# A change to a kernel

A Trainium2 kernel in Tile. Each change is traced through the code before it is run; then its result is given, and at the end why.

## The inputs

From the reference program:

~~~python
kernel_name = 'mk_hybrid_d2_jaxref_r8_1fa5bc'
~~~

The reference program's inputs, by name, type and shape:

~~~text
L0_attn_a_x: float32 [32, 256, 128]
L0_attn_a_ln_gamma: float32 [128]
L0_attn_a_ln_beta: float32 [128]
L0_attn_a_in_w_f: float32 [512, 128]
L0_attn_a_conv_w_f: float32 [256, 1, 4]
L0_attn_a_conv_b_f: float32 [256]
L0_attn_a_xp_w_f: float32 [40, 256]
L0_attn_a_dtp_w_f: float32 [256, 8]
L0_attn_a_dtp_b_f: float32 [256]
L0_attn_a_A_log_f: float32 [256, 16]
L0_attn_a_D_f: float32 [256]
L0_attn_a_out_w_f: float32 [128, 256]
L0_attn_a_in_w_b: float32 [512, 128]
L0_attn_a_conv_w_b: float32 [256, 1, 4]
L0_attn_a_conv_b_b: float32 [256]
L0_attn_a_xp_w_b: float32 [40, 256]
L0_attn_a_dtp_w_b: float32 [256, 8]
L0_attn_a_dtp_b_b: float32 [256]
L0_attn_a_A_log_b: float32 [256, 16]
L0_attn_a_D_b: float32 [256]
L0_attn_a_out_w_b: float32 [128, 256]
L0_attn_a_proj_w: float32 [128, 256]
L0_attn_a_proj_b: float32 [128]
L0_attn_b_A: float32 [128, 128]
L0_attn_b_B: float32 [128, 128]
L0_attn_b_C: float32 [128, 128]
L0_attn_b_gamma: float32 [128]
L0_attn_b_beta: float32 [128]
L0_ffn_dw_kernel: float32 [128, 1, 3]
L0_ffn_dw_bias: float32 [128]
L0_ffn_pw_w: float32 [128, 128]
L0_ffn_pw_b: float32 [128]
L0_ffn_router_w: float32 [8, 128]
L0_ffn_router_b: float32 [8]
L0_ffn_expert_w: float32 [8, 128, 128]
L0_ffn_expert_b: float32 [8, 128]
L0_ffn_out_w: float32 [128, 128]
L0_ffn_out_b: float32 [128]
L0_ffn_norm_w: float32 [128]
L0_ffn_ff_down_w: float32 [32, 128]
L0_ffn_ff_down_b: float32 [32]
L0_ffn_ff_up_w: float32 [128, 32]
L0_ffn_ff_up_b: float32 [128]
L1_attn_a_qkv_w: float32 [128, 384]
L1_attn_a_qkv_b: float32 [384]
L1_attn_a_rq_w: float32 [128, 32]
L1_attn_a_rq_b: float32 [32]
L1_attn_a_rkv_w: float32 [128, 64]
L1_attn_a_rkv_b: float32 [64]
L1_attn_a_rout_w: float32 [32, 128]
L1_attn_a_rout_b: float32 [128]
L1_attn_a_out_w: float32 [128, 128]
L1_attn_a_out_b: float32 [128]
L1_attn_a_gl_w: float32 [8, 1]
L1_attn_a_gr_w: float32 [8, 1]
L1_attn_b_Wq: float32 [128, 128]
L1_attn_b_Wk: float32 [128, 128]
L1_attn_b_Wv: float32 [128, 128]
L1_attn_b_Wo: float32 [128, 128]
L1_ffn_ln_gamma: float32 [128]
L1_ffn_ln_beta: float32 [128]
L1_ffn_router_w: float32 [128, 8]
L1_ffn_gate_up_w: float32 [8, 128, 1024]
L1_ffn_down_w: float32 [8, 512, 128]
L1_ffn_shared_gate_up_w: float32 [128, 256]
L1_ffn_shared_down_w: float32 [128, 128]
~~~

## The kernel

This version passes the check below. Parts that the changes do not touch are left out, as marked.

~~~python
from contextlib import ExitStack, nullcontext
from typing import Any, NamedTuple
import ml_dtypes
import numpy as np
import concourse.bacc as bacc
import concourse.bass as bass
import concourse.tile as tile
from concourse import mybir
from concourse._compat import with_exitstack
from concourse.bass_utils import run_bass_kernel_spmd
F32 = mybir.dt.float32
BF16 = mybir.dt.bfloat16
I32 = mybir.dt.int32
U32 = mybir.dt.uint32
AF = mybir.ActivationFunctionType
ALU = mybir.AluOpType
AX = mybir.AxisListType
PSUM = bass.MemoryType.PSUM
P = 128
B, L = 32, 256
NT = B * L
CH = 512
NCH = NT // CH
DI, DS, DTR, DCONV = 256, 16, 8, 4
E = 8
H, HD = 16, 8
LH, NLAT = 4, 64
FF = 512
ROWS = NT
BLK = 256
NBLK = 2 * NT // BLK + E - 1
FILL = 30 * 3 * P
SPARE = -(-(E * ROWS + (E - 1) * BLK) // FILL) * FILL
RW = P + 2
NEG = -1.0e30
SCALE = float(1.0 / np.sqrt(HD))
# ... lines 37 to 42 left out
    def __init__(self):
        self.parts, self.at, self.n = [], {}, 0
    def add(self, name, a):
        a = np.asarray(a)
        a = a.reshape(a.shape[0], -1)
        self.parts.append(a)
        self.at[name] = (self.n, a.shape[0], a.shape[1])
        self.n += a.shape[1]
    def array(self, rows):
        out = np.zeros((rows, self.n), np.float32)
        for (start, r, w), a in zip(self.at.values(), self.parts):
            out[:r, start : start + w] = a
        return out
    def view(self, t, name):
        start, r, w = self.at[name]
        return t[0:r, start : start + w]
def halves(v):
    v = np.asarray(v)
    return np.moveaxis(v.reshape(2, P, *v.shape[1:]), 0, 1)
def col(v):
    return np.asarray(v).reshape(-1, 1)
def spaced(w, x):
    w = np.asarray(w)
    out = np.zeros((w.shape[0], 8, 16), np.float32)
    out[:, :, :HD] = w.reshape(w.shape[0], 2, 8, HD)[:, x]
    return out.reshape(w.shape[0], P)
def pack_inputs(i):
    mam, com, att, row, taps = (Packed() for _ in range(5))
    turn = np.arange(DI).reshape(2, 32, 4).transpose(0, 2, 1).reshape(DI)
# ... lines 72 to 155 left out
def shape_constants():
# ... lines 157 to 163 left out
    c1.add("rev", np.tile(np.arange(E, 0, -1, dtype=np.float32), (P, 4)))
# ... lines 165 to 177 left out
    c1.add("region", np.tile(np.arange(E, dtype=np.float32) * ROWS, (P, 1)))
# ... lines 179 to 192 left out
    half = HD // 2
    inv = np.float32(10000.0) ** (-np.arange(half, dtype=np.float32) * np.float32(2.0) / np.float32(HD))
    ang = (np.arange(L, dtype=np.float32)[:, None] * inv[None]).astype(np.float32)
    at = (feat % HD) // 2
# ... lines 197 to 205 left out
    def add_mask(allowed, reps):
        return np.tile(np.where(allowed, 0.0, NEG), (1, reps))
    q1 = q + P
    first = (k < q)[:, :P]
# ... lines 210 to 224 left out
def hybrid_kernel(ctx: ExitStack, tc, x_d, out_d, d, packs):
    nc = tc.nc
    mam, com, att, row, tap, cst, cst1 = (packs[k] for k in ("mam", "com", "att", "row", "tap", "cst", "cst1"))
    keep = ctx.enter_context(tc.tile_pool(name="keep", bufs=1))
    xs = [keep.tile([P, CH], F32, name=f"x{c}") for c in range(NCH)]
    cst_t = keep.tile([P, cst.n], F32, name="cst_t")
    row_t = keep.tile([P, row.n], F32, name="row_t")
    nc.sync.dma_start(cst_t, d["cst"])
    for c in range(NCH):
        nc.sync.dma_start(xs[c], x_d[:, c * CH : (c + 1) * CH])
    nc.scalar.dma_start(row_t, d["row"].partition_broadcast(P))
    late_t = {}
    def K(name):
        return cst.view(cst_t, name) if name in cst.at else cst1.view(late_t["cst1"], name)
    def W(name):
        return com.view(late_t["com"], name) if name in com.at else att.view(late_t["att"], name)
    def R(name):
        s, _, w = row.at[name]
        return row_t[:, s : s + w]
    ident = K("ident")
    def two(ap):
        return ap.rearrange("p (b t) -> p b t", b=2)
    def spread(pool, ps, sq, eps):
        vps = ps.tile([P, CH], F32, tag="m", name="vps")
        for t in range(4):
            nc.tensor.matmul(vps[:, t : t + 1], sq[:, t * P : (t + 1) * P], K("mean"), start=True, stop=True)
        var = pool.tile([P, 4], F32, tag="ln_var", name="var")
        nc.vector.tensor_scalar_add(var, vps[:, 0:4], eps)
        rstd = pool.tile([P, 4], F32, tag="ln_rstd", name="rstd")
# ... lines 254 to 256 left out
        rb = ps.tile([P, CH], F32, tag="m", name="rb")
        for t in range(4):
            nc.tensor.transpose(rb[:, t * P : (t + 1) * P], rstd[:, t : t + 1].to_broadcast([P, P]), ident)
        return rb
    def norm(pool, ps, src, bufs):
        cps = ps.tile([P, CH], F32, tag="m", name="cps")
        nc.tensor.matmul(cps, K("center"), src, start=True, stop=True)
        sq = pool.tile([P, CH], F32, tag="ln_sq", name="sq", bufs=bufs)
        nc.scalar.activation(sq, cps, AF.Square)
        xc = pool.tile([P, CH], F32, tag="ln_xc", name="xc", bufs=bufs)
        nc.scalar.copy(xc, cps)
        yield
        rb = yield from spread(pool, ps, sq, 1e-5)
        return xc, rb
    def pipeline(make, every, count=NCH, beside=None, newest=False):
        active, c, n = [], 0, 0
        while c < count or active:
            if c < count and n % every == 0:
                active.append(make(c))
                c += 1
            n += 1
            for g in active[::-1] if newest else list(active):
                if next(g, "end") == "end":
                    active.remove(g)
                if beside:
                    beside()
    with ExitStack() as ph:
        wp = ph.enter_context(tc.tile_pool(name="mw", bufs=1))
        mam_t = wp.tile([P, mam.n], F32, name="mam_t")
        nc.scalar.dma_start(mam_t, d["mam"])
        def M(name):
            return mam.view(mam_t, name)
        wconv, wout, A, skip = {}, {}, {}, {}
        with tc.tile_pool(name="mtap", bufs=1) as tp, tc.tile_pool(name="mprep", bufs=2, space=PSUM) as pp:
            tap_t = tp.tile([P, tap.n], F32, name="tap_t")
            nc.scalar.dma_start(tap_t, d["tap"].partition_broadcast(P))
            for k, s in enumerate("fb"):
                wconv[s] = wp.tile([P, DCONV, DI], F32, name="wconv" + s)
# ... lines 295 to 298 left out
                ea = tp.tile([P, 32], F32, name="ea" + s)
                nc.scalar.activation(ea, M("A_log" + s), AF.Exp)
                A[s] = wp.tile([P, 32], F32, name="A" + s)
                nc.vector.tensor_scalar_mul(A[s], ea, -1.0)
                wout[s] = wp.tile([P, 2, P], F32, name="wout" + s)
                skip[s] = wp.tile([P, 2, P], F32, name="skip" + s)
                pw = M("proj").rearrange("p (h o) -> p h o", h=2)[:, k, :]
                for h in range(2):
                    wps = pp.tile([P, CH], F32, tag="w", name="wps")
                    nc.tensor.matmul(wps[:, 0:P], M("out" + s)[:, h * P : (h + 1) * P], pw, start=True, stop=True)
                    nc.vector.tensor_copy(wout[s][:, h, :], wps[:, 0:P])
                    nc.vector.tensor_scalar_mul(skip[s][:, h, :], M("turn"), M("D" + s)[:, h : h + 1])
        PAD = DCONV - 1
        NX = DTR + 2 * DS + 1
        p2 = ph.enter_context(tc.tile_pool(name="m2", bufs=2))
        ps = ph.enter_context(tc.tile_pool(name="mps", bufs=2, space=PSUM))
        dram = ph.enter_context(tc.tile_pool(name="mdram", bufs=2, space=bass.MemoryType.DRAM))
        xpad = [wp.tile([P, 2, L + 2 * PAD], F32, name=f"xpad{k}") for k in range(2)]
# ... lines 317 to 319 left out
        ones = wp.tile([1, CH], F32, name="ones")
        nc.gpsimd.memset(ones, 1.0)
        outs, turn, scan = {}, [0], [None]
        def behind_scans():
            return tc.issue_after(scan[0].ins) if scan[0] else nullcontext()
        dAs = [ps.tile([P, 2, CH], F32, name=f"dA{k}", bufs=1) for k in range(2)]
        nought = wp.tile([P, 4, 1], F32, name="nought")
        nc.gpsimd.memset(nought, 0.0)
        def firsts(dA):
            return dA.rearrange("p k (b t) -> p (k b) t", b=2)[:, :, 0:1]
        nc.vector.memset(firsts(dAs[1]), 0.0)
        def rows_of(ap, at, dims, n_rows):
            return bass.AP(ap.tensor, ap.offset + at * CH, [[a * CH, n] for a, n in dims] + [[1, n_rows * CH]])
        def unit(k):
            c, s = k // 2, "fb"[k % 2]
            x, xnp = xs[c], xpad[c % 2]
            def pair():
                return ps.tile([P, 2, CH], F32, tag="m", name="m", bufs=1)
            def both(tag, bufs):
                return p2.tile([P, 2, CH], F32, tag=tag, name=tag, bufs=bufs)
            if s == "f":
                m = pair()
                nc.tensor.matmul(m[:, 0, :], K("center"), x, start=True, stop=True)
                sq = p2.tile([P, CH], F32, tag="ln_sq", name="sq", bufs=1)
                nc.scalar.activation(sq, m[:, 0, :], AF.Square)
                xc = p2.tile([P, CH], F32, tag="ln_xc", name="xc", bufs=1)
# ... lines 346 to 351 left out
                var = p2.tile([P, 8], F32, tag="ln_var", name="var")
                with behind_scans():
                    nc.vector.tensor_scalar_add(var[:, 0:4], vps[:, 0:4], 1e-5)
                    nc.vector.tensor_scalar(var[:, 4:8], vps[:, 0:4], 1.0 + 1e-5, 1e-10, ALU.mult, ALU.add)
                rstd = p2.tile([P, 8], F32, tag="ln_rstd", name="rstd")
                nc.gpsimd.tensor_tensor(rstd, var, K("mhalf"), ALU.pow)
# ... lines 358 to 360 left out
                for n in range(2):
                    for t in range(4):
                        nc.tensor.transpose(
                            m[:, n, t * P : (t + 1) * P],
                            rstd[:, 4 * n + t : 4 * n + t + 1].to_broadcast([P, P]),
                            ident,
                        )
                yield
                xin = p2.tile([P, CH], F32, tag="xin", name="xin", bufs=1)
# ... lines 370 to 372 left out
                xg = p2.tile([P, CH], F32, tag="ln_sq", name="xg", bufs=1)
                nc.vector.scalar_tensor_tensor(xg, xc, M("g"), m[:, 1, :], ALU.mult, ALU.mult)
                nc.scalar.activation(xnp[:, :, PAD : PAD + L], two(xg), AF.Identity, bias=M("b"))
                yield
            else:
                for _ in range(5):
                    yield
            m = pair()
            for h in range(2):
                for j in range(DCONV):
                    at = j if s == "f" else 2 * PAD - j
                    nc.tensor.matmul(
                        m[:, h, :],
                        wconv[s][:, j, h * P : (h + 1) * P],
                        xnp[:, :, at : at + L],
                        start=(j == 0),
                        stop=False,
                    )
                nc.tensor.matmul(
                    m[:, h, :], M("conv_b" + s)[:, h * P : (h + 1) * P], ones, start=False, stop=True
                )
                yield
# ... lines 395 to 399 left out
            for h in range(2):
                nc.tensor.matmul(m[0:NX, 0, :], xp[:, h, :], act[:, h, :], start=(h == 0), stop=(h == 1))
            xdbl = p2.tile([NX, CH], F32, tag="xdbl", name="xdbl")
            nc.scalar.activation(xdbl, m[0:NX, 0, :], AF.Identity, bias=M("one_row"))
            xdbl_d = dram.tile([2 * DS, CH], F32, tag="xdbl_d", name="xdbl_d")
            nc.sync.dma_start(xdbl_d, xdbl[DTR : DTR + 2 * DS, :])
            yield
            delta, du = both("delta", 1), both("du", 1)
            m = pair()
            for h in range(2):
                nc.tensor.matmul(m[:, h, :], M("dtp" + s)[:, h * P : (h + 1) * P], xdbl, start=True, stop=True)
            nc.scalar.activation(du, m, AF.Relu)
            nc.scalar.activation(delta, m, AF.Abs)
# ... lines 413 to 428 left out
            for n, t in (("delta", delta), ("du", du)):
                wide_d[n] = dram.tile([DI, CH], F32, tag=n + "_d", name=n + "_d")
# ... lines 431 to 442 left out
            nc.scalar.activation(gate, m, AF.Silu)
            bc = {}
            for n, at in (("B", 0), ("C", DS)):
                bc[n] = p2.tile([P, 4, CH], F32, tag="bc" + n, name="bc" + n)
                nc.sync.dma_start(
                    bc[n].rearrange("p g t -> p (g t)"), rows_of(xdbl_d, at, ((0, 32), (4, 4)), 4)
                )
            for _ in range(4):
                yield
            def load(h):
                out = []
                for n in ("delta", "du"):
                    t = p2.tile([P, 4, CH], F32, tag="wide" + n, name="wide" + n)
                    nc.sync.dma_start(
                        t.rearrange("p k t -> p (k t)"), rows_of(wide_d[n], h * P, ((4, 32), (0, 4)), 4)
                    )
                    out.append(t)
                return out
            wide = [load(0)]
            for _ in range(6):
                yield
            due, yps = [], {}
            def sum_up(i, prods):
                h, first = i // 8, i % 8 == 0
                if first:
                    yps[h] = ps.tile([P, CH], F32, tag="y", name="yps")
                    nc.tensor.matmul(
                        yps[h], skip[s][:, h, :], act[:, h, :], start=True, stop=False, skip_group_check=True
                    )
                for k in range(2):
                    at = 64 * (i % 2) + 32 * k
                    nc.tensor.matmul(
                        yps[h][at : at + 32, :],
                        K("states"),
                        prods[:, k, :],
                        start=False,
                        stop=(i % 8 > 5),
                        skip_group_check=True,
                        tile_position=(0, at),
                    )
            def gated(h):
                yg = p2.tile([P, CH], F32, tag=f"yg{s}{h}", name="yg", bufs=1)
                with behind_scans():
                    nc.vector.tensor_mul(yg, yps[h], gate[:, h, :])
                outs[s, h] = yg
            for i in range(19):
                if i < 16:
                    h, g, half = i // 8, i // 2 % 4, i % 2
                    if i == 2:
                        wide.append(load(1))
                    dw, duw = wide[h]
                    dA = dAs[i % 2]
                    if i % 4 != 1:
                        nc.scalar.copy(firsts(dA), nought)
                    for k in range(2):
                        at = 2 * i + k
                        steps = dw[:, 2 * half + k, :]
                        a = dA[:, k, :] if s == "f" else dA[:, 1 - k, :]
                        steps = steps if s == "f" else steps[:, ::-1]
                        nc.scalar.activation(
                            two(a)[:, :, 1:L], two(steps)[:, :, 1:L], AF.Exp, scale=A[s][:, at : at + 1]
                        )
                    dBu = p2.tile([P, 2, CH], F32, tag="dBu", name="dBu", bufs=4)
                    nc.gpsimd.tensor_mul(
                        dBu, duw[:, 2 * half : 2 * half + 2, :], bc["B"][:, g, :].unsqueeze(1).to_broadcast([P, 2, CH])
                    )
                    weights = bc["C"][:, g, :].unsqueeze(1).to_broadcast([P, 2, CH])
                    hs = dBu if i % 4 == 3 else dA
                    def flat(t, back=s == "b"):
                        t = t.rearrange("p k t -> p (k t)")
                        return t[:, ::-1] if back else t
                    out = flat(hs) if i % 4 == 3 else flat(hs, False)
                    scan[0] = nc.vector.tensor_tensor_scan(out, flat(dA, False), flat(dBu), 0.0, ALU.mult, ALU.add)
                    if i % 4 == 3:
                        prods = dBu
                        due.append((i + 1, lambda t=dBu, w=weights: nc.gpsimd.tensor_mul(t, t, w)))
                    else:
                        states = dA if s == "f" else dA[:, ::-1, ::-1]
                        prods = p2.tile([P, 2, CH], F32, tag="prod", name="pr", bufs=3)
                        nc.vector.tensor_mul(prods, states, weights)
                    due.append((i + 2, lambda i=i, t=prods: sum_up(i, t)))
                    if i % 8 == 7:
# ... lines 525 to 535 left out
        pipeline(unit, 16, 2 * NCH)
    late = ctx.enter_context(tc.tile_pool(name="late", bufs=1))
    routes = ctx.enter_context(tc.tile_pool(name="routes", bufs=1))
    rows_pool = ctx.enter_context(tc.tile_pool(name="rows", bufs=1, space=bass.MemoryType.DRAM))
    rows_in = [rows_pool.tile([SPARE, RW], F32, name=f"rows_in{n}") for n in range(2)]
    rows_out = rows_pool.tile([1 + 2 * NT + NBLK * BLK, P], F32, name="rows_out")
    late_t["cst1"] = late.tile([P, cst1.n], F32, name="cst1_t")
    late_t["att"] = late.tile([P, att.n], F32, name="att_t")
    mask_t = late.tile([P, d["masks"].shape[1]], BF16, name="mask_t")
# ... lines 545 to 548 left out
    ep = early.enter_context(tc.tile_pool(name="early", bufs=1))
    late_t["com"] = ep.tile([P, com.n], F32, name="com_t")
    nc.scalar.dma_start(late_t["com"], d["com"])
    n = SPARE // 30
    zero = ep.tile([P, n // P // 3 * RW], F32, name="zero")
    nc.gpsimd.memset(zero, 0.0)
    unfilled = [r[k * n : (k + 1) * n, :] for r in rows_in for k in range(30)]
    def fill(count):
        for part in unfilled[:count]:
            nc.sync.dma_start(
                part.rearrange("(p j r) f -> p j (r f)", p=P, j=3),
                zero.unsqueeze(1).to_broadcast([P, 3, n // P // 3 * RW]),
            )
        del unfilled[:count]
    identb = mask_t[:, 0:P]
    pwf = late.tile([P, 3, P], F32, name="pwf")
    pwb = late.tile([P, 1], F32, name="pwb")
    rqbs = late.tile([32, 1], F32, name="rqbs")
    with tc.tile_pool(name="prep", bufs=1, space=PSUM) as pp:
        for j in range(3):
            nc.vector.tensor_scalar_mul(pwf[:, j, :], W("pw"), W("dw")[:, j : j + 1])
        bps = pp.tile([P, CH], F32, name="bps")
        nc.tensor.matmul(bps[:, 0:1], W("pw"), W("dw_b"), start=True, stop=True)
        nc.vector.tensor_add(pwb, bps[:, 0:1], W("pw_b"))
    nc.vector.tensor_scalar_mul(rqbs, W("rq_b"), SCALE)
    def l0_ffn(c, pool, ps, pads):
        x, xp = xs[c], pads[c % len(pads)]
        def tile(tag, bufs=3, rows=P):
            return pool.tile([rows, CH], F32, tag=tag, name=tag, bufs=bufs)
        def new(tag, shape=(P, 4, E)):
            return pool.tile(list(shape), F32, tag="rt_" + tag, name="rt_" + tag)
        def wide(ap):
            return ap.unsqueeze(2).to_broadcast([P, 4, E])
        def bank(tag="m"):
            return ps.tile([P, CH], F32, tag=tag, name=tag)
# ... lines 584 to 601 left out
        nc.vector.tensor_add(
            lg,
            lps[:, 0 : 4 * E].rearrange("p (t e) -> p t e", t=4),
            R("rt0_b").unsqueeze(1).to_broadcast([P, 4, E]),
        )
        def best(v, tag):
            top = new("top" + tag, (P, 4))
            nc.vector.tensor_reduce(top, v, AX.X, ALU.max)
            eq = new("eq" + tag)
            nc.vector.tensor_tensor(eq, v, wide(top), ALU.is_equal)
            nc.vector.tensor_mul(eq, eq, rev)
            first = new("first" + tag, (P, 4))
            nc.vector.tensor_reduce(first, eq, AX.X, ALU.max)
            one = new("one" + tag)
            nc.vector.tensor_tensor(one, eq, wide(first), ALU.is_equal)
            return top, one
        top1, one1 = best(lg, "1")
        yield
        rest = new("rest")
        nc.vector.scalar_tensor_tensor(rest, one1, -3.0e38, lg, ALU.mult, ALU.add)
        top2, one2 = best(rest, "2")
        gap = new("gap", (P, 4))
# ... lines 624 to 627 left out
        w1, w2 = new("w1", (P, 4)), new("w2", (P, 4))
        nc.vector.tensor_scalar(w1, th, -0.5, 0.5, ALU.mult, ALU.add)
        nc.vector.tensor_scalar(w2, th, 0.5, 0.5, ALU.mult, ALU.add)
        nc.vector.tensor_mul(one1, one1, wide(w1))
        nc.vector.tensor_mul(one2, one2, wide(w2))
# ... lines 633 to 637 left out
        for e in range(E):
# ... lines 639 to 643 left out
            for t in range(4):
                nc.tensor.transpose(wps[:, t * P : (t + 1) * P], rw[:, t, e : e + 1].to_broadcast([P, P]), ident)
            if e == 0:
                nc.vector.tensor_mul(comb, ye, wps)
# ... lines 648 to 674 left out
    def padded(pool, n):
        out = [pool.tile([P, 2, L + 2], F32, name=f"xp{k}") for k in range(n)]
        for t in out:
            nc.gpsimd.memset(t[:, :, 0:2], 0.0)
        return out
    NG = 2
    GB, GC = B // NG, NCH // NG
    class Recurrence:
        def __init__(self, pool, g):
            self.g = g
            self.xin = pool.tile([P, GB, L], F32, name=f"xin{g}")
            self.hs = pool.tile([P, L, GB], F32, name=f"hs{g}")
        def enter(self, c, pool, ps):
            at = 2 * (c % GC)
            xc, rb = yield from norm(pool, ps, xs[c], 2)
            nc.vector.tensor_mul(self.xin[:, at : at + 2, :], two(xc), two(rb))
            yield
        def chain(self, ps):
            n = CH // GB
            for t in range(L):
                j = t % n
                if j == 0:
                    hps = ps.tile([P, n, GB], F32, tag=f"h{self.g}", name="hps", bufs=1)
# ... lines 698 to 711 left out
        def leave(self, c, pool, ps):
            at = 2 * (c % GC)
            yps = ps.tile([P, CH], F32, tag="m", name="yps")
# ... lines 715 to 717 left out
            o = pool.tile([P, CH], F32, tag="ro", name="o", bufs=2)
# ... lines 719 to 725 left out
        def __init__(self, rate):
            self.rate, self.due, self.chains = rate, 0.0, []
        def begin(self, chain):
            self.chains.append(chain)
        def step(self):
            chain = self.chains.pop(0)
            if next(chain, "end") != "end":
                self.chains.append(chain)
                return True
            return False
        def __call__(self):
            self.due = min(self.due + self.rate, 2.0)
            while self.chains and self.due >= 1.0:
                self.due -= 1.0
                self.step()
        def end(self, chain):
            while chain in self.chains:
                self.step()
    def first_layer():
        with ExitStack() as ph:
            p1 = ph.enter_context(tc.tile_pool(name="l1", bufs=1))
            p2 = ph.enter_context(tc.tile_pool(name="l2", bufs=2))
            ps = ph.enter_context(tc.tile_pool(name="lps", bufs=6, space=PSUM))
# ... lines 749 to 753 left out
            def before(c):
                g = c // GC
                yield from l0_ffn(c, p2, ps, pads)
                yield from groups[g].enter(c, p2, ps)
                done.add(c)
                if done >= set(range(g * GC, (g + 1) * GC)):
                    beside.begin(chains[g])
            def behind(c):
                if c == GC:
                    beside.end(chains[1])
                yield from groups[c // GC].leave(c, p2, ps)
                yield from l0_ffn(c, p2, ps, pads)
# ... lines 766 to 768 left out
    T = 4
    def rows(r):
        return slice(32 * r, 32 * r + 32)
    def add_mask(o, m):
        nc.tensor.matmul(o, identb, m, start=True, stop=False, skip_group_check=True)
    def keep_where(e, n, base, sign):
        nc.gpsimd.affine_select(
            e, e, [[0, n], [sign, P]], ALU.is_gt, 0.0, base=base, channel_multiplier=-sign
        )
    def by_parity(pool, src, tag, bufs):
        t = pool.tile([P, 2, CH], F32, tag=tag, name=tag, bufs=bufs)
        for j in range(2):
            nc.vector.tensor_scalar_mul(t[:, j, :], src, K("par")[:, j : j + 1])
        return t
    def attend(pools, qT, kT, kb, values, nms, masks, out):
        p2, p3, ps = pools
        m_q0, m_q1 = masks.first, masks.second
        def banks():
            return [ps.tile([P, CH], F32, tag="st", name="st", bufs=5) for r in range(T)]
# ... lines 788 to 838 left out
        for x in range(2):
            nt = ps.tile([P, CH], F32, tag="m", name="nt")
# ... lines 841 to 844 left out
            qn = p2.tile([P, CH], F32, tag="qn", name="qn", bufs=1)
# ... lines 846 to 854 left out
        def later_keys(x):
            e1 = p3.tile([P, T, 2, 2, P], F32, tag="e1", name="e1")
# ... lines 857 to 872 left out
        def earlier_keys(x, b):
            k0, cut = slice(b * L, b * L + P), slice(b * L, (b + 1) * L)
            e0 = p3.tile([P, T, 2, L], F32, tag="e0", name="e0")
# ... lines 876 to 902 left out
        def finish(x, av, e0, e1):
            weigh(av, x, 1, e0, e1)
            t = p2.tile([P, CH], F32, tag=f"avs{x}", name=f"avs{x}", bufs=1)
            nc.scalar.copy(t, av)
            avs.append(t)
        last = None
        for x in range(2):
# ... lines 910 to 919 left out
            av = ps.tile([P, CH], F32, tag="av", name="av", bufs=1)
# ... lines 921 to 926 left out
        dps = ps.tile([P, CH], F32, tag="m", name="dps")
        for x in range(2):
            nc.tensor.matmul(dps, K(f"den{x}"), avs[x], start=(x == 0), stop=(x == 1))
        rden = p2.tile([P, CH], F32, tag="rden", name="rden", bufs=1)
# ... lines 931 to 933 left out
        ops = ps.tile([P, CH], F32, tag="m", name="ops")
# ... lines 935 to 938 left out
    def attention_buffers(pool):
        vbs, nms = [], []
        for n in range(8):
            v = pool.tile([P, H, 32], F32, name=f"vb{n}")
# ... lines 943 to 947 left out
        for n in range(4):
            m = pool.tile([P, 2 * P], F32, name=f"nm{n}")
            nc.gpsimd.memset(m, 0.0)
            nms.append(m)
        def of(c):
            k = 4 * (c % 2)
            return [vbs[k : k + 2], vbs[k + 2 : k + 4]], [nms[0:2], nms[2:4]]
        return of
    def project_values(ps, src, weight, bias, vb):
        for j in range(2):
            vps = ps.tile([P, CH], F32, tag="m", name="vps")
            nc.tensor.matmul(vps[:, 0:P], src[:, j * P : (j + 1) * P], weight, start=True, stop=True)
            flat = vb[j].rearrange("p h f -> p (h f)")
            diag = bass.AP(flat.tensor, flat.offset, [list(flat.ap[0]), [64, 8], [48, 2], [1, HD]])
            v3 = vps[:, 0:P].rearrange("p (g i f) -> p g i f", g=8, i=2)
            if bias is None:
                nc.vector.tensor_copy(diag, v3)
            else:
                nc.vector.tensor_add(diag, v3, bias.rearrange("p (g i f) -> p g i f", g=8, i=2))
# ... lines 967 to 970 left out
    def l1_ffn(n_ffn):
        taken = routes.tile([P, E], F32, name=f"taken{n_ffn}")
# ... lines 973 to 975 left out
        def apart(i, group, reason):
            tc.declare_no_dep(i.ins, group=group, reason=reason)
            tc.add_to_no_dep_group(group, i.ins)
            written[group].append(i)
        def after_all(i, group):
            data = mybir.DependencyInfo(mybir.DependencyClass.Sync, mybir.DependencyReason.DATA)
            for w in written[group]:
                tc.add_manual_dep(i.ins, w.ins.name, data, reason="it reads what any of them wrote")
        def swiglu(g_ps, u_ps, s, hh):
            nc.vector.tensor_scalar(s, g_ps, -10.0, 10.0, ALU.max, ALU.min)
            nc.scalar.activation(s, s, AF.Silu)
            nc.vector.tensor_mul(hh, s, u_ps)
        def send(c, pool, ps):
            x = xs[c]
            def new(tag, shape=(P, 4, E)):
                return pool.tile(list(shape), F32, tag="rt_" + tag, name="rt_" + tag, bufs=1)
            def wide(ap):
                return ap.unsqueeze(2).to_broadcast([P, 4, E])
            rev = K("rev").rearrange("p (t e) -> p t e", t=4)
            def best(v, tag):
                top = new("top" + tag, (P, 4))
                nc.vector.tensor_reduce(top, v, AX.X, ALU.max)
                eq = new("eq" + tag)
                nc.vector.tensor_tensor(eq, v, wide(top), ALU.is_equal)
                nc.vector.tensor_mul(eq, eq, rev)
                first = new("first" + tag, (P, 4))
                nc.vector.tensor_reduce(first, eq, AX.X, ALU.max)
                one = new("one" + tag)
                nc.vector.tensor_tensor(one, eq, wide(first), ALU.is_equal)
                return top, one
            cps = ps.tile([P, CH], F32, tag="m", name="cps")
            nc.tensor.matmul(cps, K("center"), x, start=True, stop=True)
            sq = pool.tile([P, CH], F32, tag="rt_a", name="sq", bufs=1)
            nc.scalar.activation(sq, cps, AF.Square)
            xc = pool.tile([P, CH], F32, tag="rt_b", name="xc", bufs=1)
            nc.scalar.copy(xc, cps)
            yield
            vps = ps.tile([P, CH], F32, tag="m", name="vps")
# ... lines 1014 to 1021 left out
            rb = ps.tile([P, CH], F32, tag="m", name="rb")
            for t in range(4):
                nc.tensor.transpose(rb[:, t * P : (t + 1) * P], rstd[:, t : t + 1].to_broadcast([P, P]), ident)
            xn = pool.tile([P, CH], F32, tag="rt_a", name="xn", bufs=1)
# ... lines 1026 to 1028 left out
            lps = ps.tile([P, CH], F32, tag="m", name="lps")
# ... lines 1030 to 1035 left out
            tps = ps.tile([P, 4, P], F32, tag="m", name="tps")
            for t in range(4):
                nc.tensor.transpose(tps[:, t, :], xn[:, t * P : (t + 1) * P], ident)
            xt = pool.tile([P, 4, 2, RW], F32, tag="rt_b", name="xt", bufs=1)
# ... lines 1040 to 1044 left out
            g_ps = ps.tile([P, CH], F32, tag="m", name="g_ps")
            nc.tensor.matmul(g_ps, W("sgu")[:, 0:P], xn, start=True, stop=True)
            u_ps = ps.tile([P, CH], F32, tag="m", name="u_ps")
            nc.tensor.matmul(u_ps, W("sgu")[:, P : 2 * P], xn, start=True, stop=True)
            hh = pool.tile([P, CH], F32, tag="rt_s", name="hh", bufs=1)
# ... lines 1050 to 1052 left out
            acc = ps.tile([P, CH], F32, tag="m", name="acc")
# ... lines 1054 to 1071 left out
            nps = ps.tile([P, CH], F32, tag="m", name="nps")
# ... lines 1073 to 1082 left out
            slot = pool.tile([P, 8], U32, tag="rt_slot", name="slot", bufs=1)
# ... lines 1084 to 1095 left out
        def blocks():
            with ExitStack() as ph:
                p1 = ph.enter_context(tc.tile_pool(name="g1", bufs=1))
                p2 = ph.enter_context(tc.tile_pool(name="g2", bufs=2))
                p3 = ph.enter_context(tc.tile_pool(name="g3", bufs=3))
                ps = ph.enter_context(tc.tile_pool(name="gps", bufs=2, space=PSUM))
                def line(name, n):
                    return p1.tile([1, n], F32, name=name)
# ... lines 1104 to 1106 left out
                def table(rows, cols):
                    return big[:, 0 : rows * cols].rearrange("p (a b) -> p a b", a=rows)
                def down(ap, cols):
                    return ap.unsqueeze(2).to_broadcast([1, ap.shape[1], cols])
                def across(ap, rows):
                    return ap.unsqueeze(1).to_broadcast([1, rows, ap.shape[1]])
# ... lines 1113 to 1125 left out
                first = p1.tile([1, NBLK], I32, name="first")
                nc.vector.scalar_tensor_tensor(done, eb, float(ROWS), done, ALU.mult, ALU.add)
                nc.vector.tensor_copy(first, done)
                which = p1.tile([1, NBLK], I32, name="which")
# ... lines 1130 to 1132 left out
                BT = BLK // P
                def block(n):
# ... lines 1135 to 1137 left out
                    gu = p3.tile([P, 2 * FF], F32, tag="gu", name="gu", bufs=4)
                    nc.sync.dma_start(gu.unsqueeze(1), d["gu"][bass.ds(e, 1), :, :].rearrange("e p f -> p e f"))
                    dn = p3.tile([P, FF // P, P], F32, tag="dn", name="dn", bufs=6)
# ... lines 1141 to 1144 left out
                    xr = p3.tile([P, BT, RW], F32, tag="xr", name="xr", bufs=6)
# ... lines 1146 to 1149 left out
                    xps = ps.tile([P, BT, P], F32, tag="m", name="xps")
                    for t in range(BT):
                        nc.tensor.transpose(xps[:, t, :], xr[:, t, 0:P], ident)
                    xb = p2.tile([P, BLK], F32, tag="xb", name="xb", bufs=3)
                    nc.scalar.copy(xb, xps.rearrange("p t q -> p (t q)"))
                    to = p2.tile([P, BT], F32, tag="to", name="to", bufs=8)
                    nowhere = K("nowhere")[:, BT * n : BT * (n + 1)]
                    nc.vector.scalar_tensor_tensor(to, xr[:, :, P + 1], 0.0, nowhere, ALU.is_equal, ALU.mult)
                    goes = p2.tile([P, BT], U32, tag="goes", name="goes", bufs=8)
# ... lines 1159 to 1161 left out
                    hh = p2.tile([P, FF // P, BLK], F32, tag="hh", name="hh", bufs=3)
                    for k in range(0, FF // P, 2):
                        banks = []
                        for n_gu in range(2):
                            o = ps.tile([P, 2, BLK], F32, tag="gu"[n_gu], name="gu"[n_gu] + "_ps")
# ... lines 1167 to 1170 left out
                        s = p3.tile([P, 2, BLK], F32, tag="s", name="s")
# ... lines 1172 to 1174 left out
                    yps = ps.tile([P, BT, P], F32, tag="y", name="yps")
# ... lines 1176 to 1184 left out
                    y = p2.tile([P, BT, P], F32, tag="y", name="y", bufs=4)
# ... lines 1186 to 1193 left out
        def fetch(c, pool, ps, wait):
            x = xs[c]
            ys = pool.tile([P, 4, 2, P], F32, tag="ys", name="ys")
# ... lines 1197 to 1203 left out
            tps = ps.tile([P, CH], F32, tag="m", name="tps")
# ... lines 1205 to 1209 left out
    def l1_attn_a(send):
        with ExitStack() as ph:
            p1 = ph.enter_context(tc.tile_pool(name="a1", bufs=1))
            p2 = ph.enter_context(tc.tile_pool(name="a2", bufs=2))
            p3 = ph.enter_context(tc.tile_pool(name="a3", bufs=2))
            ps = ph.enter_context(tc.tile_pool(name="aps", bufs=2, space=PSUM))
            buffers = attention_buffers(p1)
            bq, bk = p1.tile([P, 2], F32, name="bq"), p1.tile([P, 2], F32, name="bk")
# ... lines 1218 to 1220 left out
            def latents(xin, lat):
                pool4 = p2.tile([P, 2 * NLAT], F32, tag="pool4", name="pool4")
                nc.vector.tensor_reduce(pool4, xin.rearrange("p (l f) -> p l f", f=4), AX.X, ALU.add)
                pool8 = p2.tile([P, 2, 2, NLAT], F32, tag="pool8", name="pool8")
# ... lines 1225 to 1227 left out
                rps = ps.tile([P, CH], F32, tag="m", name="rps")
                nc.tensor.matmul(rps[0:32, :], W("rq"), xin, start=True, stop=True)
                rq = p2.tile([32, CH], F32, tag="rq", name="rq", bufs=1)
                nc.scalar.activation(rq, rps[0:32, :], AF.Identity, bias=rqbs, scale=SCALE)
                yield
                kps = ps.tile([P, CH], F32, tag="m", name="kps")
                nc.tensor.matmul(kps[0:32, 0 : 2 * NLAT], W("rkv")[:, 0:32], pool4, start=True, stop=True)
                rk = p2.tile([32, 2 * NLAT], F32, tag="rk", name="rk")
                nc.scalar.activation(rk, kps[0:32, 0 : 2 * NLAT], AF.Identity, bias=W("rk_b"), scale=0.25)
                rkbs, rvbs = [], []
                for b in range(2):
                    rkb = p2.tile([32, LH, NLAT], F32, tag="rkb", name="rkb")
# ... lines 1240 to 1246 left out
                for b in range(2):
                    vps = ps.tile([P, CH], F32, tag="m", name="vps")
# ... lines 1249 to 1255 left out
                    rv = p2.tile([P, 32], F32, tag="rv", name="rv")
                    nc.vector.scalar_tensor_tensor(rv, vps[:, 0:32], 0.25, R("rv_b"), ALU.mult, ALU.add)
                    rvb = p2.tile([P, 2, 32], F32, tag="rvb", name="rvb")
# ... lines 1259 to 1265 left out
                def spread(ap):
                    return ap.unsqueeze(2).to_broadcast([P, 2 * LH, NLAT])
                prs, pts = [], []
                for b in range(2):
                    sps = ps.tile([P, CH], F32, tag="m", name="sps")
# ... lines 1271 to 1280 left out
                    nmax = p2.tile([P, 2 * LH], F32, tag="lnmax", name="nmax")
                    nc.vector.tensor_reduce(nmax, s3, AX.X, ALU.max, negate=True)
                    pr = p2.tile([P, 2 * LH, NLAT], F32, tag="lpr", name="pr")
# ... lines 1284 to 1287 left out
                for b in range(2):
                    pr = prs[b]
                    den = p2.tile([P, 2 * LH], F32, tag="lden", name="den")
# ... lines 1291 to 1294 left out
                for b in range(2):
                    tps = ps.tile([P, 2, L], F32, tag="m", name="tps")
# ... lines 1297 to 1304 left out
                    pt = p2.tile([P, 2, L], F32, tag="lpt", name="pt")
# ... lines 1306 to 1308 left out
                lps = ps.tile([P, CH], F32, tag="m", name="lps")
# ... lines 1310 to 1321 left out
            def chunk(c):
                x = xs[c]
                xin = p2.tile([P, CH], F32, tag="xin", name="xin", bufs=2)
# ... lines 1325 to 1328 left out
                for y in range(2):
                    for n, full, bias in (("q", qT, bq), ("k", kT, bk)):
                        pps = ps.tile([P, CH], F32, tag="m", name="pps")
                        nc.tensor.matmul(pps, W(f"a{n}{y}"), xin, start=True, stop=True)
                        t = p2.tile([P, CH], F32, tag=f"{n}T{y}", name=f"{n}T{y}", bufs=2 if n == "q" else 3)
# ... lines 1334 to 1340 left out
                local = p2.tile([P, CH], F32, tag="local", name="local", bufs=1)
                lat = p2.tile([32, CH], F32, tag="lat", name="lat", bufs=1)
                side = latents(xin, lat)
                vbs, nms = buffers(c)
                def values(b):
                    project_values(ps, xin[:, b * L : (b + 1) * L], W("wv"), R("bv"), vbs[b])
                    return vbs[b]
# ... lines 1348 to 1354 left out
                rps = ps.tile([P, CH], F32, tag="m", name="rps")
                nc.tensor.matmul(rps, W("rout"), lat, start=True, stop=True)
                rem = p2.tile([P, CH], F32, tag="rem", name="rem", bufs=1)
                nc.scalar.activation(rem, rps, AF.Identity, bias=W("rout_b"))
                yield
                gps = ps.tile([P, CH], F32, tag="m", name="gps")
                nc.tensor.matmul(gps, W("gl"), local, start=True, stop=False)
                nc.tensor.matmul(gps, W("gr"), rem, start=False, stop=True)
                gt = p2.tile([P, CH], F32, tag="rden", name="gt", bufs=1)
# ... lines 1364 to 1370 left out
                ops = ps.tile([P, CH], F32, tag="m", name="ops")
# ... lines 1372 to 1376 left out
    def l1_attn_b(fetch, send):
        with ExitStack() as ph:
            p1 = ph.enter_context(tc.tile_pool(name="c1", bufs=1))
            p2 = ph.enter_context(tc.tile_pool(name="c2", bufs=2))
            p3 = ph.enter_context(tc.tile_pool(name="c3", bufs=2))
            ps = ph.enter_context(tc.tile_pool(name="cps", bufs=2, space=PSUM))
            buffers = attention_buffers(p1)
            def chunk(c):
                x = xs[c]
                yield from fetch(c, p2, ps, 4)
                xin = p2.tile([P, CH], F32, tag="xin", name="xin", bufs=2)
# ... lines 1388 to 1391 left out
                for y in range(2):
                    for n in "qk":
                        t = p2.tile([P, CH], F32, tag=f"rot{n}{y}", name=f"rot{n}{y}", bufs=2 if n == "q" else 3)
                        u = p2.tile([P, CH], F32, tag="rot2", name="u")
                        for w, tab, dst in ((f"W{n}{y}", "cos" + n, t), (f"W{n}s{y}", "sin" + n, u)):
                            rps = ps.tile([P, CH], F32, tag="m", name="rps")
# ... lines 1398 to 1406 left out
                o = p2.tile([P, CH], F32, tag="o", name="o")
                vbs, nms = buffers(c)
                def values(b):
                    project_values(ps, xin[:, b * L : (b + 1) * L], W("Wv"), None, vbs[b])
                    return vbs[b]
# ... lines 1412 to 1414 left out
                ops = ps.tile([P, CH], F32, tag="m", name="ops")
# ... lines 1416 to 1428 left out
    with tc.tile_pool(name="last", bufs=4) as p, tc.tile_pool(name="lastps", bufs=2, space=PSUM) as ps:
        def leave(c):
            yield from fetch1(c, p, ps, 3)
            nc.sync.dma_start(out_d[:, c * CH : (c + 1) * CH], xs[c])
        pipeline(leave, 1)
def kernel(**inputs):
# ... lines 1435 to 1451 left out
    d = {
        n: nc.dram_tensor(f"in_{n}", a.shape, BF16 if n == "masks" else F32, kind="ExternalInput").ap()
        for n, a in arrays.items()
    }
    out = nc.dram_tensor("out_0", (P, NT), F32, kind="ExternalOutput").ap()
# ... lines 1457 to 1463 left out
~~~

## The check

Each version is built for the chip and then run in the instruction-level simulator with its race detector on. The run must end, and the outputs must be finite and agree with the reference within bounds. A version can fail by a data race, a semaphore race, a deadlock, NaN or inf, wrong values, a read of memory that it has not written, or a refusal by the build. The simulator fills memory that was never written with NaN and refuses most reads of bytes that still belong to an earlier tile. Tile gives a tile its slot at its first write; tiles of one tag take their slots in the order in which the code first writes them, while other ready work may be reordered; a deadlock over slots is found when the kernel is built.

## Change 1, to the kernel above

~~~diff
--- before.py
+++ after.py
@@ -323,11 +323,18 @@
         def behind_scans():
             return tc.issue_after(scan[0].ins) if scan[0] else nullcontext()
         dAs = [ps.tile([P, 2, CH], F32, name=f"dA{k}", bufs=1) for k in range(2)]
+        dA1 = ps.tile([P, 1, CH], F32, name="dA1", bufs=1)
         nought = wp.tile([P, 4, 1], F32, name="nought")
         nc.gpsimd.memset(nought, 0.0)
         def firsts(dA):
             return dA.rearrange("p k (b t) -> p (k b) t", b=2)[:, :, 0:1]
-        nc.vector.memset(firsts(dAs[1]), 0.0)
+        nc.vector.memset(firsts(dA1), 0.0)
+        ITEMS = [
+            (h, 2 * gg + odd, k, n)
+            for h in range(2)
+            for gg in range(2)
+            for odd, k, n in ((0, 0, 2), (0, 2, 1), (1, 0, 2), (0, 3, 1), (1, 2, 2))
+        ]
         def rows_of(ap, at, dims, n_rows):
             return bass.AP(ap.tensor, ap.offset + at * CH, [[a * CH, n] for a, n in dims] + [[1, n_rows * CH]])
         def unit(k):
@@ -399,7 +406,7 @@
             m = pair()
             for h in range(2):
                 nc.tensor.matmul(m[0:NX, 0, :], xp[:, h, :], act[:, h, :], start=(h == 0), stop=(h == 1))
-            xdbl = p2.tile([NX, CH], F32, tag="xdbl", name="xdbl")
+            xdbl = p2.tile([NX, CH], F32, tag="xdbl", name="xdbl", bufs=1)
             nc.scalar.activation(xdbl, m[0:NX, 0, :], AF.Identity, bias=M("one_row"))
             xdbl_d = dram.tile([2 * DS, CH], F32, tag="xdbl_d", name="xdbl_d")
             nc.sync.dma_start(xdbl_d, xdbl[DTR : DTR + 2 * DS, :])
@@ -463,20 +470,20 @@
                 yield
             due, yps = [], {}
             def sum_up(i, prods):
-                h, first = i // 8, i % 8 == 0
-                if first:
-                    yps[h] = ps.tile([P, CH], F32, tag="y", name="yps")
+                h, _, k0, count = ITEMS[i]
+                if i % 10 == 0:
+                    yps[h] = ps.tile([P, CH], F32, tag="y", name="yps", bufs=1)
                     nc.tensor.matmul(
                         yps[h], skip[s][:, h, :], act[:, h, :], start=True, stop=False, skip_group_check=True
                     )
-                for k in range(2):
-                    at = 64 * (i % 2) + 32 * k
+                for k in range(count):
+                    at = 32 * (k0 + k)
                     nc.tensor.matmul(
                         yps[h][at : at + 32, :],
                         K("states"),
                         prods[:, k, :],
                         start=False,
-                        stop=(i % 8 > 5),
+                        stop=(i % 10 in (7, 9)),
                         skip_group_check=True,
                         tile_position=(0, at),
                     )
@@ -485,43 +492,49 @@
                 with behind_scans():
                     nc.vector.tensor_mul(yg, yps[h], gate[:, h, :])
                 outs[s, h] = yg
-            for i in range(19):
-                if i < 16:
-                    h, g, half = i // 8, i // 2 % 4, i % 2
+            def flat(t, back):
+                t = t.rearrange("p k t -> p (k t)")
+                return t[:, ::-1] if back else t
+            for i in range(len(ITEMS) + 3):
+                if i < len(ITEMS):
+                    h, g, k0, count = ITEMS[i]
                     if i == 2:
                         wide.append(load(1))
                     dw, duw = wide[h]
-                    dA = dAs[i % 2]
-                    if i % 4 != 1:
+                    alone = count == 1
+                    if alone:
+                        dA = dA1
+                    else:
+                        dA = dAs[turn[0] % 2]
+                        turn[0] += 1
                         nc.scalar.copy(firsts(dA), nought)
-                    for k in range(2):
-                        at = 2 * i + k
-                        steps = dw[:, 2 * half + k, :]
-                        a = dA[:, k, :] if s == "f" else dA[:, 1 - k, :]
+                    for k in range(count):
+                        at = 16 * h + 4 * g + k0 + k
+                        steps = dw[:, k0 + k, :]
+                        a = dA[:, k if s == "f" else count - 1 - k, :]
                         steps = steps if s == "f" else steps[:, ::-1]
                         nc.scalar.activation(
                             two(a)[:, :, 1:L], two(steps)[:, :, 1:L], AF.Exp, scale=A[s][:, at : at + 1]
                         )
-                    dBu = p2.tile([P, 2, CH], F32, tag="dBu", name="dBu", bufs=4)
+                    back = s == "b"
+                    dBu = p2.tile([P, count, CH], F32, tag=f"dBu{count}", name="dBu", bufs=3)
                     nc.gpsimd.tensor_mul(
-                        dBu, duw[:, 2 * half : 2 * half + 2, :], bc["B"][:, g, :].unsqueeze(1).to_broadcast([P, 2, CH])
-                    )
-                    weights = bc["C"][:, g, :].unsqueeze(1).to_broadcast([P, 2, CH])
-                    hs = dBu if i % 4 == 3 else dA
-                    def flat(t, back=s == "b"):
-                        t = t.rearrange("p k t -> p (k t)")
-                        return t[:, ::-1] if back else t
-                    out = flat(hs) if i % 4 == 3 else flat(hs, False)
-                    scan[0] = nc.vector.tensor_tensor_scan(out, flat(dA, False), flat(dBu), 0.0, ALU.mult, ALU.add)
-                    if i % 4 == 3:
+                        dBu, duw[:, k0 : k0 + count, :], bc["B"][:, g, :].unsqueeze(1).to_broadcast([P, count, CH])
+                    )
+                    weights = bc["C"][:, g, :].unsqueeze(1).to_broadcast([P, count, CH])
+                    out = flat(dBu, back) if alone else flat(dA, False)
+                    scan[0] = nc.vector.tensor_tensor_scan(
+                        out, flat(dA, False), flat(dBu, back), 0.0, ALU.mult, ALU.add
+                    )
+                    if alone:
                         prods = dBu
                         due.append((i + 1, lambda t=dBu, w=weights: nc.gpsimd.tensor_mul(t, t, w)))
                     else:
-                        states = dA if s == "f" else dA[:, ::-1, ::-1]
+                        states = dA[:, ::-1, ::-1] if back else dA
                         prods = p2.tile([P, 2, CH], F32, tag="prod", name="pr", bufs=3)
                         nc.vector.tensor_mul(prods, states, weights)
                     due.append((i + 2, lambda i=i, t=prods: sum_up(i, t)))
-                    if i % 8 == 7:
+                    if i % 10 == 9:
                         due.append((i + 3, lambda h=h: gated(h)))
                 for n, f in due:
                     if n == i:
@@ -533,7 +546,7 @@
                     nc.tensor.matmul(m[:, 0, :], wout[q][:, h, :], outs[q, h], start=(n == 0), stop=(n == 3))
                 nc.vector.scalar_tensor_tensor(x, m[:, 0, :], M("proj_b"), x, ALU.add, ALU.add)
                 yield
-        pipeline(unit, 16, 2 * NCH)
+        pipeline(unit, 20, 2 * NCH)
     late = ctx.enter_context(tc.tile_pool(name="late", bufs=1))
     routes = ctx.enter_context(tc.tile_pool(name="routes", bufs=1))
     rows_pool = ctx.enter_context(tc.tile_pool(name="rows", bufs=1, space=bass.MemoryType.DRAM))
~~~

### Trace

1. The diff in order.
 - A new PSUM tile `dA1 = ps.tile([P, 1, CH], F32, name="dA1", bufs=1)` is added in pool `mps`. The VectorE memset of first columns moves from `dAs[1]` to it. `ITEMS` is added with 20 entries.
 - `xdbl` goes from 2 buffers to 1.
 - `sum_up` reads `ITEMS`, tag `y` goes to `bufs=1`, and the strips and `stop` change.
 - The scan loop runs 23 trips. It uses `dA1` for single-state items and `dAs[turn[0] % 2]` for pairs. Tag `dBu` (4 buffers) becomes `dBu1` and `dBu2` (3 each). `gated` is queued at `i % 10 == 9`, for trip `i + 3`.
 - `pipeline(unit, 16, ...)` becomes `pipeline(unit, 20, ...)`.

2. Does `ITEMS` cover each state once? For gg=0 it gives (g0,k0-1), (g0,k2), (g1,k0-1), (g0,k3), (g1,k2-3). For gg=1 the same holds with g=2,3, and h adds ten more entries. The old scale column was 2i+k with i=8h+2g+half. The new one is 16h+4g+k0+k. Item 4 is h=0, g=1, k0=2, so columns 6 and 7, which the old i=3 also used. Item 19 is h=1, g=3, k0=2, giving 30 and 31. Coverage is exact.

3. Do the `y` strips and the stop flags fit? Partition starts are 32*(k0+k): 64 for item 1, 96 for item 3, 64 and 96 for item 9. All are legal column tiles. Strips 0 and 32 are written last by item 7, strips 64 and 96 by item 9, matching `i % 10 in (7, 9)`. Only the skip matmul starts the group at i%10==0, and it covers all 128 partitions. The Trainium skill says such a start clears the bank's bits over the quadrants written, and the later matmuls accumulate. This closes.

4. Are the scan boundaries zero? For pairs, `nc.scalar.copy(firsts(dA), nought)` now runs every time, with shapes [P,4,1] on both sides. For a single item, `firsts(dA1)` is [P,2,1] and is memset once. Exp writes only columns 1 to 255 of each batch. The scan writes to `flat(dBu, back)`, not to `dA1`, so its zeros would survive if the tile kept its own memory. Backward, `a` is `dA[:, 0, :]` with reversed steps, and input and output are both reversed views of `dBu`. The later GpSimd product works in place on SBUF `dBu`, which is legal. The arithmetic closes.

5. SBUF growth. Before: `dBu` 4 x 4 KiB = 16, `xdbl` 2 x 2 = 4, total 20 KiB. After: 3 x 4 + 3 x 2 = 18, `xdbl` 2, total 20 KiB. There is no growth.

6. PSUM as the counts suggest: `m` 2 banks, `dAs` 2 + 2, `y` 1, single-state tile 1, so 8 banks if each tile has its own slot. That total fits exactly.

7. Does the single-state tile get its own slot? The existing line is `dAs = [ps.tile([P, 2, CH], F32, name=f"dA{k}", bufs=1) for k in range(2)]`, so its second member is named `"dA1"`. The added tile is also `name="dA1"`, in the same pool `ps`, with no `tag=`. Tiles with one tag share that tag's `bufs` slots. What tag does a tile without `tag=` take?
 The passing code settles it. `xs = [keep.tile([P, CH], F32, name=f"x{c}") ...]` makes 16 tiles in a `bufs=1` pool, all live through the kernel, and `rows_in{n}` and `xp{k}` do the same. The `x{c}` and `xp{k}` tiles can coexist only if the name distinguishes the default tags. So `dAs[1]` and the new tile both have tag `dA1` with one slot, sized to the larger, 2 banks. The banks in use are 7.

8. Who takes the slot first? `nc.vector.memset(firsts(dA1), 0.0)` is now the first write under that tag, as the memset of `dAs[1]` is gone. The single-state tile holds the slot until all its accessors finish.
 Unit 0: item 0 is a pair, with turn 0 if no unseen line moved it, so `dAs[0]`. Item 1 is single and uses `dA1`. Item 2 is a pair with turn 1, so `nc.scalar.copy(firsts(dAs[1]), nought)` is the first write of `dAs[1]`. A different starting parity would only move this to item 0.
 That write needs the slot, which is free only after the last access of `dA1`: item 18 of the last unit, in unit 31, since `NCH` is 16.

9. Could the scheduler run all later `dA1` accesses first and thereby free the slot? Item 2's product needs the scan in `dAs[1]`. `sum_up(2)` needs that product. `gated(0)` reads `yps[0]` after all its sums. `yps[1]` has tag `y` with `bufs=1`, so it cannot be written until `yps[0]` is released. Item 11's single product is read by a matmul into `yps[1]`, and later reuse of `dBu1` (3 slots) waits on those matmuls. The singles are items 1, 3, 6, 8, 11, 13, 16, 18. Slots 1 to 3 serve 1, 3, 6; item 8 reuses item 1's slot, 11 item 3's, 13 item 6's, 16 item 8's. Item 18 reuses item 11's slot, so it waits for `sum_up(11)`, hence for `yps[1]`, hence for `gated(0)`, hence for item 2.
 So item 2 waits for the release of `dA1`, which waits for item 18, which waits for item 2. The cycle is closed irrespective of ready-work reordering.

10. Could it instead overwrite silently or read foreign bytes? Tile makes the second tile of a full tag wait for the first one's release, so no access gets through to race or to read another tile's data. A shape difference within a tag is allowed, as slots take the maximum. Repeated names occur in this code with explicit tags (`name="sq"`, `name="m"`), so repetition itself is not shown to be refused.

11. Remaining places. `xdbl` with one buffer: its readers are the DMA to `xdbl_d` and the `dtp` matmuls, both within its own unit, and the next unit's write can wait for them. `pipeline` at 20 alters only when units start. Lines 395 to 399, 413 to 442 and 525 to 535 are partly unseen and are not judged.

12. Weighing. Item coverage, flags, boundary zeros and space all close. The one fault is the shared default tag `dA1` with a single slot and two tiles interleaved for the whole phase. It is met while slots are assigned in the build, on every schedule. The forecast is a deadlock over slots. The residual doubt is whether the builder treats the repeated name differently.

Verdict before the run: it deadlocks (chance of passing: 7 in 100).

### Result

The version deadlocked.

~~~text
DeadlockException: Deadlock detected!
Tile dA1_164 (needed by I-281, InstTensorCopy from kernel.py::510) is waiting for a slot of tag 'dA1' (without tag= or offset=, a tile's tag is its name) of pool 'mps' (bufs=1); all of that tag's slots are held by dA1_165.
Tile yps_426 (needed by I-427, InstMatmult from kernel.py::476) is waiting for a slot of tag 'y' of pool 'mps' (bufs=1); all of that tag's slots are held by yps_289.
Tile dBu_411 (needed by I-412, InstTensorTensor from kernel.py::521) is waiting for a slot of tag 'dBu1' of pool 'm2' (bufs=3); all of that tag's slots are held by dBu_300, dBu_342, dBu_364.
Tile dBu_380 (needed by I-381, InstTensorTensor from kernel.py::521) is waiting for a slot of tag 'dBu2' of pool 'm2' (bufs=3); all of that tag's slots are held by dBu_284, dBu_327, dBu_354.
Tile widedelta_447 (needed by I-448, InstDMACopy from kernel.py::463) is waiting for a slot of tag 'widedelta' (without tag= or offset=, a tile's tag is its name) of pool 'm2' (bufs=2); all of that tag's slots are held by widedelta_255, widedelta_277.
Tile widedu_449 (needed by I-450, InstDMACopy from kernel.py::463) is waiting for a slot of tag 'widedu' (without tag= or offset=, a tile's tag is its name) of pool 'm2' (bufs=2); all of that tag's slots are held by widedu_257, widedu_279.
If the tiles on a line above must be live at the same time, raise bufs= for their tag or give some of them another tag.
  line 1471, in kernel: with tile.TileContext(nc) as tc:
~~~

## Trying a fix

Step 7 found it: the added one-bank tile takes its name as tag, so `dA1_164` (member 1 of `dAs`) waits in pool `mps` at bufs=1 for the slot that the added tile, `dA1_165`, holds. The `yps`, `dBu` and `wide` lines follow from that wait. The repair must supply a separate tag.

~~~diff
--- before.py
+++ after.py
@@ -324,5 +324,5 @@
             return tc.issue_after(scan[0].ins) if scan[0] else nullcontext()
         dAs = [ps.tile([P, 2, CH], F32, name=f"dA{k}", bufs=1) for k in range(2)]
-        dA1 = ps.tile([P, 1, CH], F32, name="dA1", bufs=1)
+        dA1 = ps.tile([P, 1, CH], F32, name="alone", bufs=1)
         nought = wp.tile([P, 4, 1], F32, name="nought")
         nc.gpsimd.memset(nought, 0.0)
~~~

With its own name the tile has its own tag, so `dAs[1]` no longer waits for it. PSUM then needs 2 banks for `m`, 4 for `dAs`, 1 for `y` and 1 for the new tile: all 8, the total before the change. With `y` at one buffer, `gated(0)` is queued ahead of `sum_up(10)` at trip 12, which is the needed order. The residual risk is a wait hidden in left-out lines; a pass is likely. Chance of passing: 88 in 100.

The patched version passed the check.

The run confirms the repair: a separate name gives the single-state tile its own tag and slot, and no second fault showed; the patched version was not run on a chip. The patch cures the fault and gives up no part of the change and no overlap that it set out to have. The forecast's 8 banks fit. No other printed tile of pool `mps` shares a name by accident.

## Why change 1 failed

The rule that decides the case is the default tag: a tile without `tag=` or `offset=` takes its name as its tag, as the message itself states, and tiles of one tag in a pool share its `bufs` slots. Before the change the list with `name=f"dA{k}"` was the only user of its two names in the pool, so each member had a slot to itself.

On a chip. The build stops while the instructions are being ordered, so no program exists and nothing reaches a chip.

The trace in hindsight. The forecast was right. Step 7 decided it, reading the default tag from `name=f"x{c}"` with 16 live tiles in a `bufs=1` pool; steps 8 and 9 then closed the cycle. The message settles the doubt of step 12 and bears out two points of step 8: repeated names do share a tag, the memset's tile holds the slot, and the pair tile is the one that waits. Step 6's 8 banks is the count with separate slots, which the patched version has, and step 7's 7 the count with the shared one. Step 8 left the starting parity of `turn` to unseen lines, but either parity ends the same way.

To carry over. When a change adds a tile without `tag=` or `offset=`, compare its name with every tag in the same pool, given or taken from a name, with f-strings written out, because in this case an equal name meant one shared `bufs=1` slot for two tiles that must both be live.
